# A change to a kernel

A Trainium2 kernel in raw Bass. Each change is traced through the code before it is run; then its result is given, and at the end why.

## The inputs

From the reference program:

~~~python
kernel_name = 'mk_gnn_ffn_d2_gnn_r8_4e29ac'
~~~

The reference program's inputs, by name, type and shape:

~~~text
x: float32 [1250, 512]
src: int32 [41250]
dst: int32 [41250]
edge_weight: float32 [41250]
L0_gnn_W: float32 [512, 512]
L0_ffn_ln1_g: float32 [512]
L0_ffn_ln1_b: float32 [512]
L0_ffn_wq: float32 [512, 512]
L0_ffn_wk: float32 [512, 512]
L0_ffn_wv: float32 [512, 512]
L0_ffn_wo: float32 [512, 512]
L0_ffn_ln2_g: float32 [512]
L0_ffn_ln2_b: float32 [512]
L0_ffn_wr: float32 [512, 64]
L0_ffn_w1: float32 [64, 512, 256]
L0_ffn_b1: float32 [64, 256]
L0_ffn_w2: float32 [64, 256, 512]
L0_ffn_b2: float32 [64, 512]
L1_gnn_W_l: float32 [512, 512]
L1_gnn_b_l: float32 [512]
L1_gnn_W_r: float32 [512, 512]
L1_gnn_gamma: float32 [512]
L1_gnn_beta: float32 [512]
L1_ffn_Wr: float32 [512, 8]
L1_ffn_W1: float32 [8, 512, 256]
L1_ffn_b1: float32 [8, 256]
L1_ffn_W2: float32 [8, 256, 512]
L1_ffn_b2: float32 [8, 512]
~~~

## The kernel

This version passes the check below. Parts that the changes do not touch are left out, as marked.

~~~python
from contextlib import ExitStack
import concourse.bass as bass
from concourse import mybir
F32 = mybir.dt.float32
BF16 = mybir.dt.bfloat16
I16 = mybir.dt.int16
U16 = mybir.dt.uint16
I32 = mybir.dt.int32
U32 = mybir.dt.uint32
ALU = mybir.AluOpType
ACT = mybir.ActivationFunctionType
AX = mybir.AxisListType
N = 1250
D = 512
P = 125
NT = N // P
KD = D // 128
# ... lines 18 to 33 left out
TOP = 2
E0, F0 = 64, 256
WS = 8
EARLY = 5
CAP = 2 * (N * TOP // E0)
E1, F1 = 8, 256
BR = 128
NB = 4 * -(-((N * TOP + E1 * (BR - 1)) // BR) // 4)
FOURS = -(-N * TOP // (4 * BR))
# ... lines 43 to 45 left out
PLACES = NT * 128
# ... lines 47 to 49 left out
class Chain:
    def __init__(self, engine, semaphore, at):
        self.engine, self.semaphore, self.at = engine, semaphore, at
    def __call__(self, instruction):
        self.at[0] += 1
        instruction.then_inc(self.semaphore, 1)
        self.engine.wait_ge(self.semaphore, self.at[0])
# ... lines 57 to 59 left out
    def __call__(self, parts, cols, dtype=F32):
# ... lines 61 to 71 left out
def keep_busy(pe, T, bank, n):
    ones = T.ones_bf[:, 0:128]
    for _ in range(n):
        pe.matmul(T.ps[:, bank, :].rearrange("p (t e) -> p t e", t=4), ones, ones.unsqueeze(1).to_broadcast([P, 4, 128]),
                  start=True, stop=True)
def transpose_group(pe, T, rows, ready, S, use, g, first=0, banks=8):
# ... lines 78 to 88 left out
def copy_group(act, T, out, S, use, g, first=0, banks=8):
# ... lines 90 to 108 left out
def normalize(dve, link, T, out, rows, t, gain=None, shift=None):
# ... lines 110 to 113 left out
    link(dve.scalar_tensor_tensor(out=out[:, t, :], in0=rows[:, t, :], scalar=T.moments[:, t, 0:1], in1=gain,
                                  op0=ALU.subtract, op1=ALU.mult))
# ... lines 116 to 127 left out
        link(dve.scalar_tensor_tensor(out=T.hi_f, in0=T.src_f, scalar=float(k * P), in1=T.hi_f,
                                      op0=ALU.is_ge, op1=ALU.add))
# ... lines 130 to 145 left out
    link(dve.scalar_tensor_tensor(out=T.hi_col, in0=T.hi_col, scalar=float(WD), in1=T.dst_col,
                                  op0=ALU.mult, op1=ALU.add))
# ... lines 148 to 150 left out
    for a, rows in enumerate((T.lo_row, T.hi_f, T.dst_f, T.wgt)):
# ... lines 152 to 155 left out
def graph_convolution(nc, T, S, A):
# ... lines 157 to 159 left out
    def visits(engine, name, body, before=None, after=None, peel=True):
# ... lines 161 to 164 left out
        with engine.Fori(0, engine.snap(count, min_val=1, max_val=WINDOWS)) as r:
# ... lines 166 to 177 left out
    def column(columns, g, width):
        return columns[:, bass.ds(g, 1), :].rearrange("e o j -> e (o j)").unsqueeze(2).to_broadcast([EC, CJ, width])
# ... lines 180 to 187 left out
    with nc.Block() as block:
# ... lines 189 to 235 left out
        def _(dve):
# ... lines 237 to 264 left out
            def begin_pass(r):
# ... lines 266 to 269 left out
                dve.scalar_tensor_tensor(out=T.cell_col, in0=T.rel_col, scalar=0.0, in1=T.cell_any,
                                         op0=ALU.is_le, op1=ALU.mult).then_inc(S.pass_step, 1)
# ... lines 272 to 276 left out
            def body(g0, seen, first):
                for i in range(UNROLL):
# ... lines 279 to 284 left out
                    dve.tensor_tensor(T.sources[:, b], lo_iota.unsqueeze(1).to_broadcast([EC, CJ, P]),
                                      column(T.lo_col, g, P), ALU.is_equal).then_inc(S.sources_ready, 1)
# ... lines 287 to 289 left out
                    dve.tensor_tensor(T.cells[:, b], cell_iota.unsqueeze(1).to_broadcast([EC, CJ, WC]),
                                      column(T.cell_col, g, WC), ALU.is_equal).then_inc(S.cells_ready, 1)
            passed = dve.alloc_register("dve_steps")
            def end_pass(seen):
# ... lines 294 to 300 left out
                dve.tensor_scalar(T.base_all, T.base_all, float(WD), None, ALU.add).then_inc(S.pass_step, 1)
# ... lines 302 to 330 left out
        def _(act):
# ... lines 332 to 339 left out
            def turned(i):
# ... lines 341 to 345 left out
            def product_row(t):
                act.wait_ge(S.z_done, t + 1)
                act.activation(T.rows_a[:, t, :], T.ps[:P, t % 2, :], ACT.Copy).then_inc(S.z_copied, 1)
# ... lines 349 to 395 left out
        def _(pe):
            def turn(i):
                pe.wait_ge(S.z_rows, 2 * i + 2)
                for h in range(2):
                    if i > 0:
                        pe.wait_ge(S.tiles_copied, 2 * i + h - 1)
                    for k in (2 * h, 2 * h + 1):
                        for t in (2 * i, 2 * i + 1):
                            c0 = (2 * (k - 2 * h) + t - 2 * i) * P
                            last = pe.transpose(T.ps[:, 2 + h, c0:c0 + P], T.rows_a[:, t, k * 128:(k + 1) * 128],
                                                T.ident[:P, :P])
                    last.then_inc(S.tiles_turned, 1)
# ... lines 408 to 476 left out
def choose(dve, link, T, experts, chosen, gap_ready):
    for t in range(NT):
        last = dve.max(T.top[:, t, :], T.logits[:, t, 0:experts])
    link(last)
    dve.tensor_tensor(T.gap[:], T.top[:, :, 1], T.top[:, :, 0], ALU.subtract).then_inc(gap_ready, 1)
    for t in range(NT):
        last = dve.max_index(T.top_i[:, t, :], T.top[:, t, :], T.logits[:, t, 0:experts])
# ... lines 484 to 487 left out
        last = dve.tensor_tensor(T.onehot[:, j, :, 0:experts], which,
                                 T.expert[:, :, j].unsqueeze(2).to_broadcast([P, NT, experts]), ALU.is_equal)
# ... lines 490 to 527 left out
        last = dve.tensor_tensor(T.place_columns[:, j, :, 1, :], place[:, j, :, 0:columns],
                                 T.tile_iota[:].unsqueeze(2).to_broadcast([P, NT, columns]), ALU.mult)
# ... lines 530 to 541 left out
def make_choices(pe, T, bank, rows, place, columns):
    for t in range(NT):
        last = pe.matmul(T.ps[:rows, bank, 0:columns], T.place_rows[:, t * TOP + 1, :], place[:, 1, t, 0:columns],
                         start=(t == 0), stop=(t == NT - 1))
    return last
# ... lines 547 to 550 left out
def choice_ids(dve, link, T, bank, choice_bank, rows, columns):
    place, low = T.place_ids[:rows, 0:columns], T.ps[:rows, bank, 0:columns]
    link(dve.tensor_scalar(place, low, float(NT), float(NOWHERE), ALU.mult, ALU.add))
    link(dve.tensor_tensor(place, T.ps[:rows, bank, columns:2 * columns], place, ALU.add))
    return dve.scalar_tensor_tensor(out=T.sids[:rows, 0:columns], in0=T.ps[:rows, choice_bank, 0:columns],
                                    scalar=float(PLACES), in1=place, op0=ALU.mult, op1=ALU.add)
# ... lines 557 to 561 left out
def gate_matrices(act, T, t, before, ready):
    if t >= 2:
        act.wait_ge(before, t - 1)
    for j in range(TOP):
        last = act.activation(T.diagonal[:, t % 2, j, :], T.ident[:P, :P], ACT.Copy, scale=T.gate[:, t, j:j + 1])
    last.then_inc(ready, 1)
def gated_sum(pe, T, t, bank, gates_t, biases, rows):
    pe.matmul(T.ps[:P, bank, :], gates_t[:, t * P:(t + 1) * P], biases, start=True, stop=False)
    for j in range(TOP):
        last = pe.matmul(T.ps[:P, bank, :], T.diagonal[:, t % 2, j, :], rows[j][:, t, :], start=False, stop=(j == TOP - 1))
    return last
def projections(nc, T, S, A):
    with nc.Block() as block:
# ... lines 575 to 589 stand in the diff
            for weights, loaded in ((T.w_b, S.wq_loaded), (T.w_a, S.wk_loaded)):
                if j > 0:
                    pe.wait_ge(S.partial_degrees, 1)
                    for c, (c0, n) in enumerate(CHUNKS):
                        last = pe.matmul(T.ps[:, 5 + c, 0:n], T.ones[:P, :], T.rdeg[:P, c0:c0 + n], start=True, stop=True)
                    last.then_inc(S.degrees_done, 1)
                pe.wait_ge(loaded, 16)
# ... lines 597 to 616 left out
        def _(dve):
            link = Chain(dve, S.dve_chain, T.dve_at)
            dve.tensor_reduce(T.rdeg[:P, :], T.ct.rearrange("p k n -> p n k"), AX.X, ALU.add).then_inc(S.partial_degrees, 1)
            dve.wait_ge(S.degrees_done, 1)
            for c, (c0, n) in enumerate(CHUNKS):
                last = dve.tensor_scalar(T.rdeg[:, c0:c0 + n], T.ps[:, 5 + c, 0:n], 1.0, None, ALU.max)
            link(last)
            dve.reciprocal(T.rdeg[:], T.rdeg[:])
            for t in range(NT):
                dve.wait_ge(S.v_done, t + 1)
                dve.tensor_copy(T.v[:, t, :], T.ps[:P, (2 * KD * len(CHUNKS) + t) % 5, :]).then_inc(S.v_copied, 1)
        @block.scalar
        def _(act):
            j = 0
            for out in (T.qt, T.kt):
                for m in range(KD):
                    for c0, n in CHUNKS:
                        act.wait_ge(S.proj_done, j + 1)
                        act.activation(out[:, m, c0:c0 + n], T.ps[:, j % 5, 0:n], ACT.Copy).then_inc(S.proj_copied, 1)
                        j += 1
def attention(nc, T, S, A):
# ... lines 638 to 642 left out
    IN_SCORES = {1: 0, 2: 1, INVERSE: 2}
# ... lines 644 to 656 left out
    spare = [u for u in uses if u[0] not in IN_SCORES]
# ... lines 658 to 664 left out
    def wait_emptied(engine, use):
        if use in act_count:
            engine.wait_ge(S.act_emptied, act_count[use])
        else:
            engine.wait_ge(S.dve_emptied, dve_count[use])
    def wait_filled(engine, use):
        engine.wait_ge(S.bank_filled, place_of[use] + 1)
    with nc.Block() as block:
        @block.sync
        def _(sp):
            sp.dma_start(T.w_b, A.L0_ffn_wo.rearrange("(k p) n -> p k n", k=KD)).then_inc(S.wo_loaded, 16)
        @block.tensor
        def _(pe):
# ... lines 678 to 692 left out
            def turn(n, g):
                for i, (h, t) in enumerate(TURNS_OF[g]):
                    last = pe.transpose(T.ps[:P, bank_of((g, n)), i * P:(i + 1) * P],
                                        T.probs[2 * (n % 2) + h][:, t * P:(t + 1) * P], T.ident[:P, :P])
                last.then_inc(S.bank_filled, 1)
# ... lines 698 to 734 left out
        def empty_turned(engine, copy, n, g, emptied):
            wait_filled(engine, (g, n))
            bank = T.ps[:P, bank_of((g, n)), 0:4 * P]
            if g == 2:
                copy(T.probs_t[:, n % 2, :, 8 * P:N], bank.rearrange("k (h c) -> k h c", h=2)).then_inc(emptied, 1)
# ... lines 740 to 769 left out
        def _(dve):
            link = Chain(dve, S.dve_chain, T.dve_at)
            def first_maximum(n):
# ... lines 773 to 777 left out
                dve.tensor_scalar(T.neg_max[:, slot:slot + 1], T.last_max[:, n % 2:n % 2 + 1], T.row_max[:, slot:slot + 1],
                                  -SCALE, ALU.max, ALU.mult).then_inc(S.max_ready, 1)
# ... lines 780 to 792 left out
            def output(n):
# ... lines 794 to 796 left out
                dve.tensor_tensor(T.ot[:, m, t * P:(t + 1) * P], T.ps[:, bank_of((VALUES, n)), 0:P], T.inverse_t[:, n % 2, :],
                                  ALU.mult).then_inc(S.dve_emptied, 1)
# ... lines 799 to 811 left out
def first_router(nc, T, S, A):
    with nc.Block() as block:
        @block.tensor
        def _(pe):
# ... lines 816 to 848 left out
            make_table(pe, T, 7, CAP, E0).then_inc(S.table_made, 1)
            make_choices(pe, T, 1, CAP, T.onehot, E0).then_inc(S.table_made, 1)
# ... lines 851 to 873 left out
        def _(dve):
# ... lines 875 to 894 left out
            gates(dve, link, T)
            place_tiles(dve, T, T.onehot, E0)
# ... lines 897 to 909 stand in the diff
        @block.sync
        def _(sp):
            for i, v in enumerate((A.L0_ffn_ln2_g, A.L0_ffn_ln2_b)):
                sp.dma_start(T.affine[:, 2 + i, :], v.rearrange("(o d) -> o d", o=1).to_broadcast([P, D]))\
                  .then_inc(S.affine_loaded, 16)
            sp.dma_start(T.w_r, A.L0_ffn_wr.rearrange("(k p) e -> p k e", k=KD)).then_inc(S.wr_loaded, 16)
            for slot in range(EARLY):
                load_expert(sp, T, S, A, slot, slot)
            sp.wait_ge(S.x2_rows, NT)
            for p0, p1 in ((0, 120), (120, P)):
                sp.dma_start(A.rows0.rearrange("(t p) d -> p t d", t=NT)[p0:p1], T.rows_a[p0:p1]).then_inc(S.rows_stored, 16)
            sp.wait_ge(S.rows_stored, 32)
        @block.gpsimd
        def _(pool):
            for t in range(NT):
                pool.wait_ge(S.wo_used, t + 1)
                pool.tensor_tensor(T.x[:, t, :], T.x[:, t, :], T.rows_b[:, t, :], ALU.add)
# ... lines 927 to 952 stand in the diff
    LOOPS = (E0 - PEEL) // WS
    def experts(engine, step):
        for r in range(PEEL):
            step(0, r)
# ... lines 957 to 963 left out
    with nc.Block() as block:
        @block.sync
        def _(sp):
# ... lines 967 to 979 left out
            sp.dma_start(T.b2_rows, A.L0_ffn_b2).then_inc(S.b2_loaded, 16)
            for slot in range(SLOTS):
                sp.wait_ge(S.ey_stored[slot], 16 * E0 // SLOTS)
            for i in range(NT // 2):
                for j, rows in enumerate((T.all_a, T.all_c)):
                    sp.dma_start(rows[:, 2 * i:2 * i + 2],
                                 A.y0[j * PLACES:(j + 1) * PLACES].rearrange("(p t) d -> p t d", t=NT)[:, 2 * i:2 * i + 2])\
                      .then_inc(S.y_gathered[i], 16)
        @block.gpsimd
        def _(pool):
            def gather(e):
                if e >= SLOTS:
                    pool.wait_ge(S.ex_turned, e - SLOTS + 1)
                pool.indirect_dma_start(T.ex[:CAP, e % SLOTS, :], None, A.rows0,
                                        bass.IndirectOffsetOnAxis(ap=T.ids[:CAP, e:e + 1], axis=0),
                                        bounds_check=N - 1, oob_is_err=False).then_inc(S.ex_loaded[e % SLOTS], 16)
            def scatter(e):
                pool.wait_ge(S.ey_copied, e + 1)
                pool.indirect_dma_start(A.y0, bass.IndirectOffsetOnAxis(ap=T.sids[:CAP, e:e + 1], axis=0),
                                        T.ey[:CAP, e % SLOTS, :], None,
                                        bounds_check=TOP * PLACES - 1, oob_is_err=False).then_inc(S.ey_stored[e % SLOTS], 16)
# ... lines 1001 to 1006 left out
        def _(pe):
            def turn(q, r):
                wait_count(pe, S.ex_loaded[r % SLOTS], q, 16 * WS // SLOTS, 16 * (r // SLOTS + 1))
                wait_count(pe, S.ex_turned_copied, q, WS, r - 1)
                for k in range(KD):
                    last = pe.transpose(T.ps[:, r % 2, k * CAP:(k + 1) * CAP], T.ex[:CAP, r % SLOTS, k * 128:(k + 1) * 128],
                                        T.ident[:CAP, :CAP])
                last.then_inc(S.ex_turned, 1)
# ... lines 1015 to 1031 left out
            def step(q, r):
                hidden(q, r)
                if not is_last(q, r):
                    turn(q, r + 1)
                if not isinstance(q, int) or WS * q + r > 0:
                    output(q, r - 1)
# ... lines 1038 to 1041 left out
            pe.transpose(T.ps[:, 6, 0:3 * KD], T.feature_rows, T.ident[:3 * KD, :3 * KD]).then_inc(S.columns_turned, 1)
# ... lines 1043 to 1056 left out
            pe.wait_ge(S.b2_loaded, 16)
            pe.wait_ge(S.wl_copied, 2)
            for t in range(NT):
                if t >= 2:
                    pe.wait_ge(S.bias_added, t - 1)
                pe.matmul(T.ps[:P, 6 + t % 2, :], T.gates_t[:, t * P:(t + 1) * P], T.b2_rows, start=True, stop=True)\
                  .then_inc(S.bias_done, 1)
        @block.scalar
        def _(act):
# ... lines 1066 to 1070 left out
            def step(q, r):
                wait_count(act, S.eh_done, q, WS, r + 1)
                wait_count(act, S.ey_done, q, WS, r - 1)
                for f in range(FK):
                    last = act.activation(T.eh[:, r % 2, f, :], T.ps[:, 2 + r % 2, f * CAP:(f + 1) * CAP],
                                          ACT.Gelu_apprx_tanh, bias=T.eb1[:, f, bass.ds(q * WS + r, 1)])
                last.then_inc(S.eh_ready, 1)
# ... lines 1078 to 1084 left out
        def _(dve):
            def turned(q, r):
# ... lines 1087 to 1090 left out
            def output(q, r):
                wait_count(dve, S.ey_done, q, WS, r + 1)
                wait_count(dve, S.ey_stored[r % SLOTS], q, 16 * WS // SLOTS, 16 * (r // SLOTS))
                dve.tensor_copy(T.ey[:CAP, r % SLOTS, :], T.ps[:CAP, 4 + r % 2, :]).then_inc(S.ey_copied, 1)
            def step(q, r):
                if not is_last(q, r):
                    turned(q, r + 1)
                if not isinstance(q, int) or WS * q + r > 0:
                    output(q, r - 1)
# ... lines 1100 to 1104 left out
            for t in range(NT):
                dve.wait_ge(S.bias_done, t + 1)
                dve.tensor_tensor(T.x[:, t, :], T.ps[:P, 6 + t % 2, :], T.x[:, t, :], ALU.add).then_inc(S.bias_added, 1)
def second_convolution(nc, T, S, A):
    rows = (T.rows_a, T.rows_c)
    with nc.Block() as block:
        @block.tensor
        def _(pe):
            keep_busy(pe, T, 7, 12)
            for t in range(NT):
# ... lines 1115 to 1117 left out
                pe.wait_ge(S.y_gathered[t // 2], 32)
# ... lines 1119 to 1187 left out
        def _(dve):
# ... lines 1189 to 1194 left out
            def normalized(t):
                dve.wait_ge(S.rows_std, 2 * NT + t + 1)
                normalize(dve, link, T, T.rows_a, T.x, t).then_inc(S.conv_rows, 1)
# ... lines 1198 to 1208 left out
            for m in range(KD):
# ... lines 1210 to 1220 left out
                dve.tensor_tensor(shift, T.feature[:, 2, m:m + 1], shift, ALU.subtract).then_inc(S.bn_ready, 1)
# ... lines 1222 to 1224 left out
def second_router(nc, T, S, A):
    with nc.Block() as block:
        @block.sync
        def _(sp):
            sp.dma_start(T.w_r1, A.L1_ffn_Wr.rearrange("(k p) e -> p k e", k=KD)).then_inc(S.wr_loaded, 16)
            sp.dma_start(T.b2_rows1, A.L1_ffn_b2).then_inc(S.b2_loaded, 16)
            sp.dma_start(T.w1, A.L1_ffn_W1.rearrange("e (k p) f -> p e k f", k=KD)).then_inc(S.w12_loaded, 16)
            sp.dma_start(T.w2, A.L1_ffn_W2.rearrange("e (k p) n -> p e k n", k=F1 // 128)).then_inc(S.w12_loaded, 16)
            sp.dma_start(T.b1, A.L1_ffn_b1.rearrange("(o e) f -> o (e f)", o=1).to_broadcast([BR, E1 * F1]))\
              .then_inc(S.b11_loaded, 16)
            sp.wait_ge(S.f_rows, NT)
            sp.dma_start(A.rows1.rearrange("(t p) d -> p t d", t=NT)[0:120], T.rows_b[0:120]).then_inc(S.rows_stored, 16)
            sp.dma_start(A.rows1.rearrange("(t p) d -> p t d", t=NT)[120:P], T.rows_b[120:P]).then_inc(S.rows_stored, 16)
            sp.wait_ge(S.rows_stored, 64)
        @block.tensor
        def _(pe):
# ... lines 1241 to 1252 left out
            for t in range(NT):
                pe.matmul(T.ps[:, 1, 0:E1], T.ones_bf[:, 0:BR], T.onehot[:, TOP, t, 0:E1], start=(t == 0), stop=(t == NT - 1))
            count_before(pe, T, E1).then_inc(S.counted, 1)
            keep_busy(pe, T, 6, 48)
# ... lines 1257 to 1262 stand in the diff
            last.then_inc(S.gates_turned, 1)
        @block.scalar
        def _(act):
# ... lines 1266 to 1282 left out
        def _(dve):
# ... lines 1284 to 1303 left out
            link(dve.tensor_tensor(T.ended[:], T.block_iota[:].unsqueeze(2).to_broadcast([BR, NB, E1]),
                                   T.first_block[:, 1:E1 + 1].unsqueeze(1).to_broadcast([BR, NB, E1]), ALU.is_ge))
            link(dve.tensor_reduce(T.block_expert_f[:], T.ended[:], AX.X, ALU.add))
            dve.tensor_scalar(T.block_expert[:], T.block_expert_f[:], float(E1 - 1), None, ALU.min)
            link(dve.tensor_tensor(T.ended[:, 0:NB // 4, 0], T.block_iota[:].rearrange("p (f b) -> p f b", b=4)[:, :, 0],
# ... lines 1309 to 1315 stand in the diff
                                   choices.unsqueeze(2).to_broadcast([P, NT * TOP, BLOCKS - 1]), ALU.is_le))
            link(dve.tensor_reduce(within[:].rearrange("p t j -> p (t j)"), T.past[:], AX.X, ALU.add))
            link(dve.scalar_tensor_tensor(out=row[:], in0=within[:], scalar=-float(BR), in1=T.position[:],
                                          op0=ALU.mult, op1=ALU.add))
# ... lines 1320 to 1324 left out
            for j in range(TOP):
                last = dve.tensor_tensor(T.place[:, j], T.block_iota[:P].unsqueeze(1).to_broadcast([P, NT, NB]),
                                         within[:, :, j].unsqueeze(2).to_broadcast([P, NT, NB]), ALU.is_equal)
            last.then_inc(S.blocks_placed, 1)
            place_in_rows(dve, T, BR, row, S.placed)
# ... lines 1330 to 1388 stand in the diff
                                     start=(f == 0), stop=(f == FK - 1))
                last.then_inc(S.ry_done, 1)
            def step(q, r, last=False):
                if not is_first(q, r):
                    turn_hidden(q, r - 1)
                hidden(q, r)
                if not last:
# ... lines 1396 to 1494 stand in the diff
    S.const_pool, S.edges_loaded, S.ident_ready = semaphores("const_pool edges_loaded ident_ready")
    S.x_loaded = semaphores(" ".join(f"x_loaded{i}" for i in range(NT // 2)))
    S.starts_ready, S.sums_cleared = semaphores("starts_ready sums_cleared")
    S.wq_loaded, S.affine_loaded = semaphores("wq_loaded affine_loaded")
    S.w0_loaded = semaphores(" ".join(f"w0_loaded{i}" for i in range(2)))
    S.prep_done, S.prep_transposed, S.columns_ready = semaphores("prep_done prep_transposed columns_ready")
    S.dve_chain, S.rows_var, S.rows_std = semaphores("dve_chain rows_var rows_std")
    S.z_rows, S.z_done, S.z_copied = semaphores("z_rows z_done z_copied")
    S.at_added, S.ct_added, S.pass_step = semaphores("at_added ct_added pass_step")
    S.counts_done, S.weighted_ready, S.sources_ready = semaphores("counts_done weighted_ready sources_ready")
    S.products_done, S.cells_ready, S.weights_copied = semaphores("products_done cells_ready weights_copied")
    S.ew_loaded = semaphores(" ".join(f"ew_loaded{i}" for i in range(WS)))
    S.wk_loaded, S.agg_used, S.agg_done = semaphores("wk_loaded agg_used agg_done")
    S.attn_rows, S.xf_var, S.xf_std = semaphores("attn_rows xf_var xf_std")
    S.wv_loaded, S.rows_filled, S.partial_degrees = semaphores("wv_loaded rows_filled partial_degrees")
    S.degrees_done, S.proj_copied, S.proj_done = semaphores("degrees_done proj_copied proj_done")
    S.wo_loaded, S.exp_done, S.scores_done = semaphores("wo_loaded exp_done scores_done")
    S.pads_ready, S.bank_filled, S.act_emptied = semaphores("pads_ready bank_filled act_emptied")
    S.dve_emptied, S.v_copied = semaphores("dve_emptied v_copied")
    S.v_done, S.max_ready, S.inverse_ready = semaphores("v_done max_ready inverse_ready")
    S.wr_loaded, S.wo_used, S.wo_done = semaphores("wr_loaded wo_used wo_done")
    S.x2_rows, S.logits_done, S.chosen = semaphores("x2_rows logits_done chosen")
    S.counted, S.placed, S.table_made = semaphores("counted placed table_made")
    S.gates_ready, S.gates_turned = semaphores("gates_ready gates_turned")
    S.logits_ready, S.gap_ready = semaphores("logits_ready gap_ready")
    S.gap_exp, S.rows_stored = semaphores("gap_exp rows_stored")
    S.columns_loaded, S.ey_done, S.wl_loaded = semaphores("columns_loaded ey_done wl_loaded")
    S.b2_loaded, S.ex_turned = semaphores("b2_loaded ex_turned")
    S.ex_turned_copied, S.eh_ready, S.eh_done = semaphores("ex_turned_copied eh_ready eh_done")
    S.ey_copied, S.columns_turned, S.eb1_ready = semaphores("ey_copied columns_turned eb1_ready")
    S.wl_turned, S.wl_copied, S.moe_added = semaphores("wl_turned wl_copied moe_added")
    S.diagonals_ready, S.moe_done, S.conv_rows = semaphores("diagonals_ready moe_done conv_rows")
    S.ct_ready, S.means_ready, S.sums_done = semaphores("ct_ready means_ready sums_done")
    S.conv_relu, S.conv_done, S.conv_normed = semaphores("conv_relu conv_done conv_normed")
    S.conv_added, S.conv_turned = semaphores("conv_added conv_turned")
    S.bn_var, S.bn_root = semaphores("bn_var bn_root")
    [S.bn_ready] = semaphores("bn_ready")
    S.ex_loaded = semaphores(" ".join(f"ex_loaded{i}" for i in range(4)))
# ... lines 1533 to 1551 stand in the diff
        def sbuf(name, shape, dtype=F32):
            return stack.enter_context(nc.sbuf_tensor("b_" + name, shape, dtype))[:]
        def semaphores(names):
            return [stack.enter_context(nc.semaphore(name)) for name in names.split()]
        S = semaphores_by_name(semaphores)
# ... lines 1557 to 1563 stand in the diff
        T.x = sbuf("x", [P, NT, D])
        T.ident = sbuf("ident", [128, 128])
        T.before = sbuf("before", [P, P], BF16)
        T.ones_bf = sbuf("ones_bf", [P, 128], BF16)
        T.ones = sbuf("ones", [128, 128])
        T.expert_iota = sbuf("expert_iota", [P, E0])
        T.block_iota = sbuf("block_iota", [BR, NB])
        T.row_starts = sbuf("row_starts", [BR, BLOCKS])
        T.part_number = sbuf("part_number", [P, 1])
        T.tile_iota = sbuf("tile_iota", [P, NT])
        T.ids_low = sbuf("ids_low", [128, E0])
        T.ids = sbuf("ids", [128, E0], I32)
        T.ex_ids = sbuf("ex_ids", [128, 4], I32)
        T.stats = sbuf("stats", [P, 6])
        T.moments = sbuf("moments", [P, NT, 2])
        T.spread, T.std, T.rstd, T.gap = (sbuf(n, [P, NT]) for n in ("spread", "std", "rstd", "gap"))
        T.row_max, T.neg_max = (sbuf(n, [P, 4]) for n in ("row_max", "neg_max"))
        T.last_max = sbuf("last_max", [P, 2])
        T.sums2 = sbuf("sums2", [P, 2, 2])
        T.total2 = sbuf("total2", [P, 2, 2])
        T.top = sbuf("top", [P, NT, 8])
# ... lines 1585 to 1591 stand in the diff
        T.bn_std, T.bn_scale, T.bn_shift = (sbuf(n, [128, KD]) for n in ("bn_std", "bn_scale", "bn_shift"))
        T.row_iota = sbuf("row_iota", [P, 128], I16)
        T.lo_iota = T.row_iota[:, 0:P]
        T.w_r1 = sbuf("w_r1", [128, KD, E1])
# ... lines 1596 to 1602 stand in the diff
        affine = sbuf("affine", [P, 4 * D])
        r1, r2, r5, r6 = (sbuf(n, [128, NT * D]) for n in ("r1", "r2", "r5", "r6"))
        AT_END = NT * N + 8
        r34 = sbuf("r34", [128, AT_END + NT * N // 2])
# ... lines 1607 to 1654 left out
        slots = [region[:, i * slot:(i + 1) * slot] for region, n in ((r34, EARLY), (r2, 2), (r6, WS - EARLY - 2))
# ... lines 1656 to 1688 left out
        table(cut, BR, NB)
        T.place = cut(P, TOP * NT * NB, BF16).rearrange("p (j t b) -> p j t b", j=TOP, t=NT)
        cut = Carve(r6, E1 * F1)
# ... lines 1692 to 1707 stand in the diff
         "L1_ffn_b1", "L1_ffn_W2", "L1_ffn_b2"]
def by_name(places, out):
# ... lines 1710 to 1729 left out
~~~

## The check

Each version is built for the chip and then run in the instruction-level simulator with its race detector on. The run must end, and the outputs must be finite and agree with the reference within bounds. A version can fail by a data race, a semaphore race, a deadlock, NaN or inf, wrong values, a read of memory that it has not written, or a refusal by the build. The simulator fills memory that was never written with NaN and refuses most reads of bytes that still belong to an earlier tile.

## Change 1, to the kernel above

~~~diff
--- before.py
+++ after.py
@@ -575,15 +575,16 @@
         @block.sync
         def _(sp):
             sp.dma_start(T.w_v, A.L0_ffn_wv.rearrange("(k p) n -> p k n", k=KD)).then_inc(S.wv_loaded, 16)
-            spare = NB - 4 * FOURS
-            sp.dma_start(A.y1[4 * FOURS:NB].rearrange("b r d -> r b d"),
-                         T.feats.rearrange("p k n -> p (k n)")[:, 0:spare * D].rearrange("p (b d) -> p b d", b=spare))\
-              .then_inc(S.rows_filled, 16)
+            feats = T.feats.rearrange("p k n -> p (k n)")
+            for j in range(TOP):
+                spare = A.y1[j * PLACES + NT * P:(j + 1) * PLACES].rearrange("(p t) d -> p (t d)", t=NT)
+                for c0, c1 in ((0, KD * N), (KD * N, NT * D)):
+                    sp.dma_start(spare[:, c0:c1], feats[0:128 - P, 0:c1 - c0]).then_inc(S.rows_filled, 16)
             for j in range(TOP):
                 filled = A.y0[j * PLACES:(j + 1) * PLACES].rearrange("(p t) d -> p (t d)", t=NT)
                 for c0, c1 in ((0, KD * N), (KD * N, NT * D)):
-                    sp.dma_start(filled[:, c0:c1], T.feats.rearrange("p k n -> p (k n)")[:, 0:c1 - c0]).then_inc(S.rows_filled, 16)
-            sp.wait_ge(S.rows_filled, 80)
+                    sp.dma_start(filled[:, c0:c1], feats[:, 0:c1 - c0]).then_inc(S.rows_filled, 16)
+            sp.wait_ge(S.rows_filled, 128)
         @block.tensor
         def _(pe):
             j = 0
@@ -897,13 +898,9 @@
             dve.wait_ge(S.counted, 1)
             positions(dve, link, T, E0)
             place_in_rows(dve, T, CAP, T.position, S.placed)
-            keep, row = T.keep, T.scratch
+            keep = T.keep
             link(dve.tensor_scalar(keep[:], T.position[:], float(CAP), None, ALU.is_lt))
             link(dve.tensor_tensor(T.gate[:], T.gate[:], keep[:], ALU.mult))
-            link(dve.tensor_scalar(row[:], T.position[:], float(CAP - 1), None, ALU.min))
-            link(dve.scalar_tensor_tensor(out=row[:], in0=T.expert[:], scalar=float(CAP), in1=row[:],
-                                          op0=ALU.mult, op1=ALU.add))
-            dve.tensor_copy(T.row_i[:], row[:])
             gate_rows(dve, link, T, E0, S.gates_ready)
             dve.wait_ge(S.table_made, 1)
             token_ids(dve, link, T, 7, CAP, E0)
@@ -927,26 +924,6 @@
 def wait_count(engine, semaphore, q, per, n):
     if not isinstance(q, int) or per * q + n > 0:
         engine.wait_ge(semaphore, q * per + n)
-def gather_rows(pool, T, rows, slots, parts, loops, ids_ready, turned, loaded):
-    def column(q, r):
-        pool.tensor_copy(T.ex_ids[:parts, r % 4:r % 4 + 1], T.ids[:parts, bass.ds(q * 4 + r, 1)]).then_inc(ids_ready, 1)
-    def gather(q, r, last=False):
-        wait_count(pool, turned, q, 4, r - 1)
-        pool.wait_ge(ids_ready, q * 4 + (r + 1))
-        if not last:
-            column(q, r + 1)
-        pool.indirect_dma_start(slots[:parts, r % 2, :], None, rows,
-                                bass.IndirectOffsetOnAxis(ap=T.ex_ids[:parts, r % 4:r % 4 + 1], axis=0),
-                                bounds_check=N - 1, oob_is_err=False)\
-            .then_inc(loaded[r % 2], 16)
-    column(0, 0)
-    for r in range(4):
-        gather(0, r)
-    with pool.Fori(0, loops) as q:
-        for r in range(4, 8):
-            gather(q, r)
-    for r in range(4, 8):
-        gather(loops, r, isinstance(loops, int) and r == 7)
 def first_experts(nc, T, S, A):
     FK = F0 // 128
     PEEL, SLOTS, LAG = 4, 4, 6
@@ -1257,6 +1234,7 @@
             pe.wait_ge(S.partitions_placed, 2 * TOP)
             pe.wait_ge(S.placed, 3)
             make_table(pe, T, 7, BR, NB).then_inc(S.table_made, 1)
+            make_choices(pe, T, 3, BR, T.place, NB).then_inc(S.table_made, 1)
             pe.wait_ge(S.gates_ready, 2)
             for t in range(NT):
                 last = pe.transpose(T.ps[:E1, 4 + t // 4, t % 4 * P:(t % 4 + 1) * P], T.gate_rows[:, t, 0:E1], T.ident[:P, :P])
@@ -1309,7 +1287,6 @@
                                    T.first_block[:, E1:E1 + 1].to_broadcast([BR, NB // 4]), ALU.is_lt))
             link(dve.tensor_reduce(T.totals[:, 0:1], T.ended[:, 0:NB // 4, 0], AX.X, ALU.add))
             dve.tensor_scalar(T.loops[0:1, 0:1], T.totals[0:1, 0:1], 2.0, None, ALU.subtract)
-            dve.tensor_scalar(T.loops[0:1, 1:2], T.totals[0:1, 0:1], 2.0, 2.0, ALU.mult, ALU.subtract)
             within, row, at = T.keep, T.scratch, T.begin
             choices = T.position[:].rearrange("p t j -> p (t j)")
             link(dve.tensor_tensor(T.past[:], T.row_starts[:P, 1:].unsqueeze(1).to_broadcast([P, NT * TOP, BLOCKS - 1]),
@@ -1330,59 +1307,101 @@
             dve.wait_ge(S.blocks_placed, 1)
             place_tiles(dve, T, T.place, NB).then_inc(S.placed, 1)
             dve.wait_ge(S.placed, 3)
-            link(dve.scalar_tensor_tensor(out=row[:], in0=within[:], scalar=float(BR), in1=row[:], op0=ALU.mult, op1=ALU.add))
-            dve.tensor_copy(T.row_i[:], row[:])
             gate_rows(dve, link, T, E1, S.gates_ready)
             dve.wait_ge(S.table_made, 3)
             token_ids(dve, link, T, 7, BR, NB)
 def second_experts(nc, T, S, A):
     FK = F1 // 128
+    SLOTS = 4
+    def loops_of(engine):
+        return engine.value_load(T.loops[0:1, 0:1], min_val=FOURS - 2, max_val=NB // 4 - 2)
     def blocks(engine, step):
-        pairs = engine.value_load(T.loops[0:1, 1:2], min_val=2 * FOURS - 2, max_val=NB // 2 - 2)
-        for r in range(2):
+        loops = loops_of(engine)
+        for r in range(4):
             step(0, r)
-        with engine.Fori(0, pairs) as q:
-            for r in range(2, 4):
+        with engine.Fori(0, loops) as q:
+            for r in range(4, 8):
                 step(q, r)
-        step(pairs, 2)
-        step(pairs, 3, last=True)
-        return pairs, 3
+        for r in range(4, 8):
+            step(loops, r, last=(r == 7))
+        return loops, 7
     def is_first(q, r):
-        return isinstance(q, int) and 2 * q + r == 0
+        return isinstance(q, int) and 4 * q + r == 0
     def expert_of(engine, q, r):
-        return engine.value_load(T.block_expert[0:1, bass.ds(q * 2 + r, 1)], min_val=0, max_val=E1 - 1)
+        return engine.value_load(T.block_expert[0:1, bass.ds(q * 4 + r, 1)], min_val=0, max_val=E1 - 1)
     with nc.Block() as block:
         @block.gpsimd
         def _(pool):
-            loops = pool.value_load(T.loops[0:1, 0:1], min_val=FOURS - 2, max_val=NB // 4 - 2)
-            gather_rows(pool, T, A.rows1, T.rx, BR, loops, S.rx_ids_ready, S.rx_turned, S.rx_loaded)
+            def token_column(q, r):
+                pool.tensor_copy(T.ex_ids[:, r % 4:r % 4 + 1], T.ids[:, bass.ds(q * 4 + r, 1)]).then_inc(S.rx_ids_ready, 1)
+            def place_column(q, r):
+                pool.tensor_copy(T.ey_ids[:, r % 4:r % 4 + 1], T.sids[:, bass.ds(q * 4 + r, 1)]).then_inc(S.rx_ids_ready, 1)
+            def gather(q, r):
+                pool.indirect_dma_start(T.rx[:, r % 4, :], None, A.rows1,
+                                        bass.IndirectOffsetOnAxis(ap=T.ex_ids[:, r % 4:r % 4 + 1], axis=0),
+                                        bounds_check=N - 1, oob_is_err=False).then_inc(S.rx_loaded[r % 4], 16)
+            def scatter(q, r, stored):
+                pool.wait_ge(S.ry_copied, q * 4 + (r + 1))
+                place_column(q, r + 1)
+                pool.indirect_dma_start(A.y1, bass.IndirectOffsetOnAxis(ap=T.ey_ids[:, r % 4:r % 4 + 1], axis=0),
+                                        T.ry[:, r % 4, :], None, bounds_check=TOP * PLACES - 1, oob_is_err=False)\
+                    .then_inc(stored, 16)
+            def turn(q, r):
+                wait_count(pool, S.rx_turned, q, 4, r - 3)
+                pool.wait_ge(S.rx_ids_ready, q * 8 + (r + 2 if r < 4 else 2 * r - 2))
+                token_column(q, r + 1)
+                gather(q, r)
+                if not isinstance(q, int) or r >= 4:
+                    scatter(q, r - 4, S.ry_stored[r % 4])
+            pool.wait_ge(S.places_ready, 1)
+            token_column(0, 0)
+            place_column(0, 0)
+            loops = loops_of(pool)
+            for r in range(4):
+                turn(0, r)
+            with pool.Fori(0, loops) as q:
+                for r in range(4, 8):
+                    turn(q, r)
+            for r in range(4, 8):
+                turn(loops, r)
+            for r in range(8, 12):
+                pool.wait_ge(S.rx_ids_ready, loops * 8 + (r + 6))
+                scatter(loops, r - 4, S.ry_last)
+        @block.sync
+        def _(sp):
+            sp.wait_ge(S.ry_last, 64)
+            for i in range(NT // 2):
+                for j, rows in enumerate((T.all_a, T.all_d)):
+                    sp.dma_start(rows[:, 2 * i:2 * i + 2],
+                                 A.y1[j * PLACES:(j + 1) * PLACES].rearrange("(p t) d -> p t d", t=NT)[:, 2 * i:2 * i + 2])\
+                      .then_inc(S.y_gathered[i], 16)
         @block.tensor
         def _(pe):
             def turn(q, r):
-                wait_count(pe, S.rx_loaded[r % 2], q, 16, 16 * (r // 2 + 1))
-                wait_count(pe, S.rx_copied, q, 2, r - 1)
+                wait_count(pe, S.rx_loaded[r % SLOTS], q, 16, 16 * (r // SLOTS + 1))
+                wait_count(pe, S.rx_copied, q, 4, r - 1)
                 for k in range(KD):
-                    last = pe.transpose(T.ps[:, r % 2, k * BR:(k + 1) * BR], T.rx[:, r % 2, k * 128:(k + 1) * 128], T.ident[:])
+                    last = pe.transpose(T.ps[:, r % 2, k * BR:(k + 1) * BR], T.rx[:, r % SLOTS, k * 128:(k + 1) * 128], T.ident[:])
                 last.then_inc(S.rx_turned, 1)
             def hidden(q, r):
                 e = expert_of(pe, q, r)
-                wait_count(pe, S.rx_copied, q, 2, r + 1)
-                wait_count(pe, S.rh_summed, q, 2, r - 1)
+                wait_count(pe, S.rx_copied, q, 4, r + 1)
+                wait_count(pe, S.rh_summed, q, 4, r - 1)
                 for k in range(KD):
                     last = pe.matmul(T.ps[:, 2 + r % 2, 0:F1], T.rx_t[:, r % 2, k, :],
                                      T.w1[:, bass.ds(e, 1), k, :].rearrange("p o f -> p (o f)"),
                                      start=(k == 0), stop=(k == KD - 1))
                 last.then_inc(S.rh_done, 1)
             def turn_hidden(q, r):
-                wait_count(pe, S.rh_ready, q, 2, r + 1)
-                wait_count(pe, S.rh_copied, q, 2, r - 1)
+                wait_count(pe, S.rh_ready, q, 4, r + 1)
+                wait_count(pe, S.rh_copied, q, 4, r - 1)
                 for f in range(FK):
                     last = pe.transpose(T.ps[:, 4 + r % 2, f * BR:(f + 1) * BR], T.rh[:, r % 2, f * 128:(f + 1) * 128], T.ident[:])
                 last.then_inc(S.rh_turned, 1)
             def output(q, r):
                 e = expert_of(pe, q, r)
-                wait_count(pe, S.rh_copied, q, 2, r + 1)
-                wait_count(pe, S.ry_copied, q, 2, r - 1)
+                wait_count(pe, S.rh_copied, q, 4, r + 1)
+                wait_count(pe, S.ry_copied, q, 4, r - 1)
                 for f in range(FK):
                     last = pe.matmul(T.ps[:, 6 + r % 2, :], T.rh_t[:, r % 2, f, :],
                                      T.w2[:, bass.ds(e, 1), f, :].rearrange("p o n -> p (o n)"),
@@ -1396,99 +1415,82 @@
                     turn(q, r + 1)
                 if not is_first(q, r):
                     output(q, r - 1)
-            keep_busy(pe, T, 7, 26)
+            keep_busy(pe, T, 1, 26)
             pe.wait_ge(S.w12_loaded, 32)
             turn(0, 0)
             end = blocks(pe, step)
             turn_hidden(*end)
             output(*end)
+            pe.wait_ge(S.b2_loaded, 32)
+            for t in range(NT):
+                if t >= 2:
+                    pe.wait_ge(S.bias_added, NT + t - 1)
+                pe.matmul(T.ps[:P, t % 2, :], T.gates_t1[:, t * P:(t + 1) * P], T.b2_rows1, start=True, stop=True)\
+                  .then_inc(S.bias_done, 1)
         @block.scalar
         def _(act):
             def hidden(q, r):
-                wait_count(act, S.rh_summed, q, 2, r + 1)
-                wait_count(act, S.rh_turned, q, 2, r - 1)
+                wait_count(act, S.rh_summed, q, 4, r + 1)
+                wait_count(act, S.rh_turned, q, 4, r - 1)
                 act.activation(T.rh[:, r % 2, :], T.rh_sum[:, r % 2, :], ACT.Gelu).then_inc(S.rh_ready, 1)
             def turned(q, r):
-                wait_count(act, S.rh_turned, q, 2, r + 1)
-                wait_count(act, S.ry_done, q, 2, r - 1)
+                wait_count(act, S.rh_turned, q, 4, r + 1)
+                wait_count(act, S.ry_done, q, 4, r - 1)
                 act.activation(T.rh_t[:, r % 2], T.ps[:, 4 + r % 2, 0:F1].rearrange("p (f c) -> p f c", f=FK), ACT.Copy)\
                    .then_inc(S.rh_copied, 1)
-            def store(q, r, stored):
-                wait_count(act, S.ry_copied, q, 2, r + 1)
-                act.dma_start(A.y1[bass.ds(q * 2 + r, 1)].rearrange("o c d -> (o c) d"), T.ry[:, r % 2, :])\
-                   .then_inc(stored, 16)
             def step(q, r, last=False):
                 if not is_first(q, r):
                     turned(q, r - 1)
                 hidden(q, r)
-                if not is_first(q, r):
-                    store(q, r - 1, S.ry_last if last else S.ry_stored[(r - 1) % 2])
             act.preload_act_table(ACT.Gelu)
             end = blocks(act, step)
             turned(*end)
-            store(*end, S.ry_last)
-            act.wait_ge(S.ry_last, 32)
+            out = A.out.rearrange("(t p) d -> p t d", t=NT)
+            for i in range(NT // 2):
+                act.wait_ge(S.out_ready, 2 * i + 2)
+                for p0, p1 in ((0, 120), (120, P)):
+                    act.dma_start(out[p0:p1, 2 * i:2 * i + 2], T.x[p0:p1, 2 * i:2 * i + 2]).then_inc(S.out_stored, 16)
+            act.wait_ge(S.out_stored, 16 * NT)
         @block.vector
         def _(dve):
             def turned(q, r):
-                wait_count(dve, S.rx_turned, q, 2, r + 1)
-                wait_count(dve, S.rh_done, q, 2, r - 1)
+                wait_count(dve, S.rx_turned, q, 4, r + 1)
+                wait_count(dve, S.rh_done, q, 4, r - 1)
                 dve.tensor_copy(T.rx_t[:, r % 2], T.ps[:, r % 2, :].rearrange("p (k c) -> p k c", k=KD)).then_inc(S.rx_copied, 1)
             def hidden(q, r):
                 e = expert_of(dve, q, r)
-                wait_count(dve, S.rh_done, q, 2, r + 1)
-                wait_count(dve, S.rh_ready, q, 2, r - 1)
+                wait_count(dve, S.rh_done, q, 4, r + 1)
+                wait_count(dve, S.rh_ready, q, 4, r - 1)
                 dve.tensor_tensor(T.rh_sum[:, r % 2, :], T.ps[:, 2 + r % 2, 0:F1],
                                   T.b1_of[:, bass.ds(e, 1), :].rearrange("p o f -> p (o f)"), ALU.add).then_inc(S.rh_summed, 1)
             def output(q, r):
-                wait_count(dve, S.ry_done, q, 2, r + 1)
-                wait_count(dve, S.ry_stored[r % 2], q, 16, 16 * (r // 2))
-                dve.tensor_copy(T.ry[:, r % 2, :], T.ps[:, 6 + r % 2, :]).then_inc(S.ry_copied, 1)
+                wait_count(dve, S.ry_done, q, 4, r + 1)
+                wait_count(dve, S.ry_stored[r % SLOTS], q, 16, 16 * (r // SLOTS))
+                dve.tensor_copy(T.ry[:, r % SLOTS, :], T.ps[:, 6 + r % 2, :]).then_inc(S.ry_copied, 1)
             def step(q, r, last=False):
                 hidden(q, r)
                 if not last:
                     turned(q, r + 1)
                 if not is_first(q, r):
                     output(q, r - 1)
+            link = Chain(dve, S.dve_chain, T.dve_at)
+            dve.memset(T.sids[:, NB:], 0)
+            choice_ids(dve, link, T, 7, 3, BR, NB).then_inc(S.places_ready, 1)
             dve.wait_ge(S.b11_loaded, 16)
             turned(0, 0)
             end = blocks(dve, step)
             output(*end)
-def finish(nc, T, S, A):
-    rows = (T.rows_a, T.rows_d)
-    with nc.Block() as block:
-        @block.gpsimd
-        def _(pool):
-            for t in range(NT):
-                for j in range(TOP):
-                    pool.indirect_dma_start(rows[j][:, t, :], None, A.y1.rearrange("b c d -> (b c) d"),
-                                            bass.IndirectOffsetOnAxis(ap=T.row_i[:, t, j:j + 1], axis=0))\
-                        .then_inc(S.y1_gathered[t // 2], 16)
-        @block.scalar
-        def _(act):
-            for t in range(NT):
-                gate_matrices(act, T, t, S.moe1_done, S.diagonals1_ready)
-        @block.tensor
-        def _(pe):
-            pe.wait_ge(S.b2_loaded, 32)
-            for t in range(NT):
-                if t >= 8:
-                    pe.wait_ge(S.out_ready, t - 7)
-                pe.wait_ge(S.diagonals1_ready, t + 1)
-                pe.wait_ge(S.y1_gathered[t // 2], 64)
-                gated_sum(pe, T, t, t % 8, T.gates_t1, T.b2_rows1, rows).then_inc(S.moe1_done, 1)
-        @block.vector
-        def _(dve):
-            for t in range(NT):
-                dve.wait_ge(S.moe1_done, t + 1)
-                dve.tensor_tensor(T.x[:, t, :], T.ps[:P, t % 8, :], T.x[:, t, :], ALU.add).then_inc(S.out_ready, 1)
-        @block.sync
-        def _(sp):
-            for t in range(NT):
-                sp.wait_ge(S.out_ready, t + 1)
-                for p0, p1 in ((0, 120), (120, P)):
-                    sp.dma_start(A.out[t * P + p0:t * P + p1], T.x[p0:p1, t, :]).then_inc(S.out_stored, 16)
-            sp.wait_ge(S.out_stored, 32 * NT)
+            for t in range(NT):
+                dve.wait_ge(S.bias_done, NT + t + 1)
+                dve.tensor_tensor(T.x[:, t, :], T.ps[:P, t % 2, :], T.x[:, t, :], ALU.add).then_inc(S.bias_added, 1)
+            dve.wait_ge(S.bias_added, 2 * NT)
+            rows = (T.rows_a, T.rows_d)
+            for t in range(NT):
+                dve.wait_ge(S.y_gathered[t // 2], 64)
+                link(dve.scalar_tensor_tensor(out=T.x[:, t, :], in0=rows[0][:, t, :], scalar=T.gate[:, t, 0:1],
+                                              in1=T.x[:, t, :], op0=ALU.mult, op1=ALU.add))
+                dve.scalar_tensor_tensor(out=T.x[:, t, :], in0=rows[1][:, t, :], scalar=T.gate[:, t, 1:2],
+                                         in1=T.x[:, t, :], op0=ALU.mult, op1=ALU.add).then_inc(S.out_ready, 1)
 def semaphores_by_name(semaphores):
     S = Named()
     S.tiles_copied, S.tiles_turned = semaphores("tiles_copied tiles_turned")
@@ -1533,19 +1535,18 @@
     S.ey_stored = semaphores(" ".join(f"ey_stored{i}" for i in range(4)))
     S.bias_done, S.bias_added = semaphores("bias_done bias_added")
     S.y_gathered = semaphores(" ".join(f"y_gathered{i}" for i in range(NT // 2)))
-    S.y1_gathered = semaphores(" ".join(f"y1_gathered{i}" for i in range(NT // 2)))
     [S.w12_loaded] = semaphores("w12_loaded")
     S.b11_loaded, S.f_rows = semaphores("b11_loaded f_rows")
     S.rx_ids_ready, S.rx_turned = semaphores("rx_ids_ready rx_turned")
     S.rx_copied, S.rh_summed, S.rh_done = semaphores("rx_copied rh_summed rh_done")
     S.rh_ready, S.rh_copied, S.rh_turned = semaphores("rh_ready rh_copied rh_turned")
     S.ry_copied, S.ry_done, S.ry_last = semaphores("ry_copied ry_done ry_last")
-    S.moe1_done, S.diagonals1_ready, S.out_ready = semaphores("moe1_done diagonals1_ready out_ready")
+    S.places_ready, S.out_ready = semaphores("places_ready out_ready")
     [S.out_stored] = semaphores("out_stored")
     [S.ones_bf_ready] = semaphores("ones_bf_ready")
     S.partitions_placed, S.blocks_placed = semaphores("partitions_placed blocks_placed")
-    S.rx_loaded = semaphores(" ".join(f"rx_loaded{i}" for i in range(2)))
-    S.ry_stored = semaphores(" ".join(f"ry_stored{i}" for i in range(2)))
+    S.rx_loaded = semaphores(" ".join(f"rx_loaded{i}" for i in range(4)))
+    S.ry_stored = semaphores(" ".join(f"ry_stored{i}" for i in range(4)))
     return S
 def program(nc, A):
     with ExitStack() as stack:
@@ -1557,7 +1558,7 @@
         A.rows0 = nc.dram_tensor("rows0", [N, D], F32).ap()
         A.y0 = nc.dram_tensor("y0", [TOP * PLACES, D], F32).ap()
         A.rows1 = nc.dram_tensor("rows1", [N, D], F32).ap()
-        A.y1 = nc.dram_tensor("y1", [NB, BR, D], F32).ap()
+        A.y1 = nc.dram_tensor("y1", [TOP * PLACES, D], F32).ap()
         T = Named()
         T.dve_at = [0]
         T.ps = stack.enter_context(nc.psum_tensor("ps", [128, 8, 512], F32))
@@ -1585,7 +1586,6 @@
         T.top_i = sbuf("top_i", [P, NT, 8], U32)
         T.expert, T.gate, T.position, T.keep, T.begin, T.scratch = (
             sbuf(n, [P, NT, TOP]) for n in ("expert", "gate", "position", "keep", "begin", "scratch"))
-        T.row_i = sbuf("row_i", [P, NT, TOP], I32)
         T.feature = sbuf("feature", [128, 3, KD])
         T.bn_parts = sbuf("bn_parts", [128, KD, 3, 6])
         T.bn_moments = sbuf("bn_moments", [128, KD, 2])
@@ -1596,7 +1596,7 @@
         T.totals = sbuf("totals", [BR, E1])
         T.first_block = sbuf("first_block", [BR, E1 + 1])
         T.block_expert_f = sbuf("block_expert_f", [BR, NB])
-        T.loops = sbuf("loops", [1, 2], I32)
+        T.loops = sbuf("loops", [1, 1], I32)
         T.block_expert = sbuf("block_expert", [BR, NB], I32)
         T.rdeg = sbuf("rdeg", [128, N])
         w_a, w_b = (sbuf(n, [128, KD, D]) for n in ("w_a", "w_b"))
@@ -1692,16 +1692,16 @@
         T.below = cut(BR, E1 * BLOCKS).rearrange("p (e k) -> p e k", e=E1)
         T.ended = cut(BR, NB * E1).rearrange("p (b e) -> p b e", b=NB)
         T.past = cut(P, NT * TOP * (BLOCKS - 1)).rearrange("p (c k) -> p c k", c=NT * TOP)
+        T.sids, T.place_ids, T.ey_ids = cut(BR, NB + 1, I32), cut(BR, NB), cut(BR, 4, I32)
         second_router(nc, T, S, A)
         T.b1_of = T.b1.rearrange("p (e f) -> p e f", e=E1)
         cut = Carve(r1)
-        T.rx = cut(128, 2 * D).rearrange("p (s d) -> p s d", s=2)
+        T.rx = cut(128, 4 * D).rearrange("p (s d) -> p s d", s=4)
         T.rx_t = cut(128, 2 * KD * BR).rearrange("p (s k c) -> p s k c", s=2, k=KD)
         T.rh_sum, T.rh = (cut(128, 2 * F1).rearrange("p (s f) -> p s f", s=2) for _ in range(2))
         T.rh_t = cut(128, 2 * F1).rearrange("p (s f c) -> p s f c", s=2, f=F1 // 128)
-        T.ry = cut(128, 2 * D).rearrange("p (s d) -> p s d", s=2)
+        T.ry = r5[:, 0:4 * D].rearrange("p (s d) -> p s d", s=4)
         second_experts(nc, T, S, A)
-        finish(nc, T, S, A)
 NAMES = ["x", "src", "dst", "edge_weight", "L0_gnn_W", "L0_ffn_ln1_g", "L0_ffn_ln1_b", "L0_ffn_wq", "L0_ffn_wk",
          "L0_ffn_wv", "L0_ffn_wo", "L0_ffn_ln2_g", "L0_ffn_ln2_b", "L0_ffn_wr", "L0_ffn_w1", "L0_ffn_b1", "L0_ffn_w2",
          "L0_ffn_b2", "L1_gnn_W_l", "L1_gnn_b_l", "L1_gnn_W_r", "L1_gnn_gamma", "L1_gnn_beta", "L1_ffn_Wr", "L1_ffn_W1",
~~~

### Trace

1. Hunks in order.
- projections: y1 filler becomes four DMAs from `feats`; `rows_filled` wait goes 80 → 128.
- first_router: `row_i` arithmetic removed.
- `gather_rows` removed.
- second_router, PE: `make_choices` into bank 3, `table_made` +1. DVE: `loops[0,1]` and `row_i` removed.
- second_experts: unroll by 4; rx and ry have 4 slots; Pool scatters into y1; SP loads `all_a`, `all_d`; bias, gating and output storing move here. `finish` is removed.
- Names: `ry_stored` and `rx_loaded` are 4 each; `places_ready` is new; `y1_gathered`, `moe1_done` and `diagonals1_ready` go. y1 is [2560, 512]. `sids`, `place_ids`, `ey_ids` are cut after b1 in r6. rx has 4·D in r1; ry is `r5[:, 0:4*D]`.

2. Constants. (2500+1016)//128 = 27, so NB = 28. FOURS = 5. Loops range from 3 to 5. PLACES = 1280.

3. Filler. `A.y1[j * PLACES + NT * P:(j + 1) * PLACES]` is 30 rows, viewed as 3 × 5120. The pieces 0:5000 and 5000:5120 match `feats[0:3, 0:5000]` and `[0:3, 0:120]`. DMAs: 4 for y1 and 4 for y0, 8·16 = 128, the wait. Are other y1 rows left unwritten? Blocks cover every choice (no capacity test in this layer), so p·10+t for p < 125 fills rows 0..1249 of each half. Filler and scatter together cover all 2560.

4. Second router. PE makes the table (`table_made` 3), then choices (4). DVE waits 3 and reads only bank 7. Bank 3 is first read in the next block. Gate transposes use banks 4, 5, 6, so bank 3 survives. Earlier users of bank 3 in this block are in left-out lines. `T.place` is complete, since `placed` 3 follows `blocks_placed`.

5. Start of second_experts. `choice_ids` reads banks 7 and 3. `keep_busy(pe, T, 1, 26)` now avoids bank 7. PE writes bank 3 in hidden(0,1) after `rx_copied` 2, and bank 7 in output(0,1) later still. Both follow DVE's turned(0,0), which is behind `choice_ids` in DVE order, and its links wait for the reads except the last one. That last one reads bank 3 and is followed on the strict FIFO queue by the copy that raises `rx_copied`. Closed. The memset of `sids[:, 28]` precedes the increment of `places_ready` on the same queue, with linked waits in between.

6. Block indices. Blocks 0..3, then 4q+4..4q+7, then 4·loops+4..+7. The total is 4(loops+2), which equals 4·totals. At loops = 5 the last is 27, inside `block_expert`. `place_column(loops, 8)` reads column 28 of 29. `token_column` reads ids column 28 of 64; rows 78..127 of that column have no printed writer, but the removed `column(q, r + 1)` made the identical read, because `isinstance(loops, int)` was false; and the copied column is never used by a gather.

7. `rx_ids_ready` on Pool. Two columns give 2. turn 0 waits 2, →3; turn 1 waits 3, →4; turn 2 waits 4, →5; turn 3 waits 5, →6. turn 4 waits 6, →8; 5 waits 8, →10; 6 waits 10, →12; 7 waits 12, →14. With q=1, r=4: 8+6 = 14. Tail r=8 waits loops·8+14, →+15; r=11 waits +17. All match.

8. Deadlock? turn(r) needs `ry_copied` for block r−4. PE emits output(r−4) in step(r−3), after turn(r−2); gather r−2 is already issued. The tail issues no gather. No cycle.

9. rx slots: gather r waits `rx_turned` ≥ r−3, so block r−4 has left slot r%4. `rx_loaded[r%4]` ≥ 16q+16(r//4+1): block 4 wants 32 on slot 0, right. In ry, output of block B waits 16·(B//4) on its slot, so scatter B−4 has landed. One DMA at a time uses each such semaphore.

10. Are index columns overwritten too soon? turn 3 writes `ex_ids` slot 0 by token_column(4), with `wait_count(..., 0)` skipped, so gather 0 need not have landed. Likewise place_column(r+1) overwrites scatter r−3's slot, while DVE's `ry_stored` wait is for scatter r−4. The danger depends on when indices are read. The Trainium skill's DMA page says SWDGE descriptors are built by Q7 cores 0 and 1, so the indices are consumed on Pool while descriptors are generated. The GPSIMD page warns that consecutive instructions are no barrier between cores. Here turn 3 waits for all cores' copy of column 3, issued behind gather 1, so cores 0 and 1 are past gather 0. For scatter r−3, the later awaited columns do the same. It closes if the index read belongs to descriptor generation; if the detector holds the index until the DMA lands, it is a race. This remains the main doubt.

11. Contents of rx. Padding ids leave rows untouched and the transpose would pass on NaN. The carve places are partly unseen; the y0 loads into 128-partition `all_*` regions, filled from y0's filler, appear intended to make such regions finite. The lines that place them are left out. The same holds for `all_d` and for what lives in r5.

12. Loads at the end. SP waits `ry_last` 64, all four last scatters. Earlier scatters: the last four outputs on DVE waited for `ry_stored` of blocks 4·loops..+3, and these precede `ry_copied` and the last scatters. So all of y1 has landed, and rx, rh_t and ry are finished with. If `all_d` lies over r6, b1 was last used ahead of the final scatter.

13. Bias. PE banks 0 and 1: last copies were awaited through `rx_copied` in hidden. `bias_done` goes 11..20, `bias_added` waits 11..18 for t=2..9, both continuing from 10. `b2_loaded` 32 matches two loads. DVE waits 20, then `y_gathered` 64 = 32 earlier + 32 now. The first gated sum is linked before the second reads x. Gates are fp32 [P,1] scalars, and all other operands are SBUF.

14. Output. ACT waits `out_ready` 2i+2 and issues 10 DMAs, 160 = 16·NT. The shapes [120,2,512] and [5,2,512] match. y1's `PLACES` layout (p t) agrees with the load. Semaphores fall by two in number.

15. Weighing. Printed counts, slots, banks and shapes all close. The riskiest new access is the overwrite of `ex_ids`/`ey_ids`, closed by `pool.wait_ge(S.rx_ids_ready, ...)` together with descriptor generation on Pool. Residual risk lies there and in unseen region placement. The forecast is a pass.

Verdict before the run: it passes the check (chance of passing: 73 in 100).

### Result

The version failed with a data race.

~~~text
RaceCondition: Single-core race (core 0)
WRITE(b_ex_ids) without proper synchronization with prior op READ(b_ex_ids) that updates rx_loaded0 to 16, but this WRITE only waited on rx_loaded0 >= 0.
Prior Instruction I-10007 :  PL DMACopy out=[dt.float32@b_r1_set:[[5120, 128], [1, 512]]] in=[dt.float32@rows1_set:[[512, 1250], [1, 512]], dt.int32@b_ex_ids_set:[[4, 128], [1, 1]], R[Pool_val_1249_10005]] queue=qPoolDynamic mode=Copy oob_is_err=False cce_op=AluOpType.bypass single_packet=False ant_dge_precooked=False  update:S[rx_loaded0]+=16
Current Instruction I-10019 :  PL TensorCopy wait:S[rx_ids_ready]>=5 out=[dt.int32@b_ex_ids_set:[[4, 128], [1, 1]]] in=[dt.int32@b_ids_set+4:[[64, 128], [1, 1]]]  update:S[rx_ids_ready]++1
~~~

## Trying a fix

Step 10 found this fault: `token_column(0, 4)` in `turn(0, 3)`, the TensorCopy behind `rx_ids_ready` >= 5, rewrites `b_ex_ids` column 0 while gather 0 reads it, with `rx_loaded0` awaited only to 0. `place_column` has the same slip. Each column should be copied after its slot's previous DMA has landed.

~~~diff
--- before.py
+++ after.py
@@ -1341,7 +1341,8 @@
                                         bass.IndirectOffsetOnAxis(ap=T.ex_ids[:, r % 4:r % 4 + 1], axis=0),
                                         bounds_check=N - 1, oob_is_err=False).then_inc(S.rx_loaded[r % 4], 16)
-            def scatter(q, r, stored):
+            def scatter(q, r, copied, stored):
                 pool.wait_ge(S.ry_copied, q * 4 + (r + 1))
-                place_column(q, r + 1)
+                place_column(q, r)
+                pool.wait_ge(S.rx_ids_ready, q * 8 + copied)
                 pool.indirect_dma_start(A.y1, bass.IndirectOffsetOnAxis(ap=T.ey_ids[:, r % 4:r % 4 + 1], axis=0),
                                         T.ry[:, r % 4, :], None, bounds_check=TOP * PLACES - 1, oob_is_err=False)\
@@ -1349,12 +1350,10 @@
             def turn(q, r):
                 wait_count(pool, S.rx_turned, q, 4, r - 3)
-                pool.wait_ge(S.rx_ids_ready, q * 8 + (r + 2 if r < 4 else 2 * r - 2))
-                token_column(q, r + 1)
+                token_column(q, r)
+                pool.wait_ge(S.rx_ids_ready, q * 8 + (r + 1 if r < 4 else 2 * r - 3))
                 gather(q, r)
                 if not isinstance(q, int) or r >= 4:
-                    scatter(q, r - 4, S.ry_stored[r % 4])
+                    scatter(q, r - 4, 2 * r - 2, S.ry_stored[r % 4])
             pool.wait_ge(S.places_ready, 1)
-            token_column(0, 0)
-            place_column(0, 0)
             loops = loops_of(pool)
             for r in range(4):
@@ -1366,6 +1365,5 @@
                 turn(loops, r)
             for r in range(8, 12):
-                pool.wait_ge(S.rx_ids_ready, loops * 8 + (r + 6))
-                scatter(loops, r - 4, S.ry_last)
+                scatter(loops, r - 4, r + 5, S.ry_last)
         @block.sync
         def _(sp):
~~~

Before column r is copied, `rx_turned` shows gather r-4 landed; before a place column, `ry_copied` shows the same slot's scatter landed, through DVE's `ry_stored` wait. Counts run 1 to 4, then 5/6 to 11/12 per loop of 8, and 13 to 16 in the tail. No new cycle appears, because each copy is awaited on its own engine. Unseen contents of `r1` and `r5`, or a hidden fault in the closing stages, remain the risk. A pass is likelier than not. Chance of passing: 74 in 100.

The patched version passed the check.

The pass confirms that copying each column only after its slot's last DMA has landed cures the reported fault, though the patched version was not run on a chip. The `place_column` half was not tested alone. The change keeps its four slots and the `r - 3` gather distance. It gives up copying an index column one block ahead. `dve.memset(T.sids[:, NB:], 0)` and column NB of `sids` now serve no reader and could go.

## Why change 1 failed

The rule that decides: a DMA's read of its index column counts as running until its own semaphore update, and increments from Pool's copies around it do not end it. The message states this rule. The removed `gather_rows` met it through `wait_count(pool, turned, q, 4, r - 1)`, since PE turns a block only after its gather has landed.

Whether a chip is harmed is unclear. The Trainium skill's DMA page has Pool's Q7 cores compute descriptors before data moves, which suggests early index reads. That is no completion order.

The trace in hindsight. Step 10 found the exact pair and left it as the main doubt, closed only if the index read belongs to descriptor generation. Step 15 then took it as closed, which is false. Both steps rest on the assumption that later awaited column copies show the indices to be consumed. That is an inference about descriptor generation; the check needs an order after the DMA's own semaphore update. Comparing the new `r - 3` with the removed `r - 1`, on an index ring still four deep, would have shown which completion wait was lost.

Step 10 treated a second fault of the same kind in the same way: `place_column(q, r + 1)` rewrites the `ey_ids` column of scatter r−3, while DVE's `ry_stored` wait ahead of `ry_copied` is for scatter r−4. No run shows this as a message, but the patched version removes it by copying column r after that same wait, where the landed scatter r−4 is the one that used the column. Recounted for the failing version, the `rx_ids_ready` values of step 7 hold.

To carry over. When a ring of index columns feeds indirect DMAs, check for each rewrite that a wait or an explicit drain on Pool covers the completion of the earlier DMA that read the column; increments from the copies around it do not count.
